# A change to a kernel

A Trainium2 kernel in Tile. Each change is traced through the code before it is run; then its result is given, and at the end why.

## The inputs

From the reference program:

~~~python
kernel_name = 'mk_metaformer_d2_conv_nhwc96_c05b38'
~~~

The reference program's inputs, by name, type and shape:

~~~text
x: float32 [8, 128, 128, 96]
L0_conv_w1: float32 [192, 96]
L0_conv_soa1_scale: float32 [1]
L0_conv_soa1_bias: float32 [1]
L0_conv_cw0: float32 [16, 9, 192, 2]
L0_conv_cw1: float32 [8, 4, 192, 2]
L0_conv_cw2: float32 [24, 13, 192, 2]
L0_conv_sp_w: float32 [48, 96]
L0_conv_bn_gamma: float32 [48]
L0_conv_bn_beta: float32 [48]
L0_conv_bn_mean: float32 [48]
L0_conv_bn_var: float32 [48]
L0_conv_fc1: float32 [36, 144]
L0_conv_mlp_scale: float32 [1]
L0_conv_mlp_bias: float32 [1]
L0_conv_fc2: float32 [576, 36]
L0_conv_w2: float32 [96, 192]
L0_ffn_W1: float32 [384, 96]
L0_ffn_b1: float32 [384]
L0_ffn_W2: float32 [96, 384]
L0_ffn_b2: float32 [96]
L1_conv_w1: float32 [192, 96]
L1_conv_soa1_scale: float32 [1]
L1_conv_soa1_bias: float32 [1]
L1_conv_cw0: float32 [16, 9, 192, 2]
L1_conv_cw1: float32 [8, 4, 192, 2]
L1_conv_cw2: float32 [24, 13, 192, 2]
L1_conv_sp_w: float32 [48, 96]
L1_conv_bn_gamma: float32 [48]
L1_conv_bn_beta: float32 [48]
L1_conv_bn_mean: float32 [48]
L1_conv_bn_var: float32 [48]
L1_conv_fc1: float32 [36, 144]
L1_conv_mlp_scale: float32 [1]
L1_conv_mlp_bias: float32 [1]
L1_conv_fc2: float32 [576, 36]
L1_conv_w2: float32 [96, 192]
L1_ffn_W1: float32 [384, 96]
L1_ffn_b1: float32 [384]
L1_ffn_W2: float32 [96, 384]
L1_ffn_b2: float32 [96]
~~~

## The kernel

This version passes the check below. Parts that the changes do not touch are left out, as marked.

~~~python
from contextlib import ExitStack
import numpy as np
import concourse.bass as bass
import concourse.tile as tile
from concourse import mybir
from concourse._compat import with_exitstack
from concourse.masks import make_identity
F32 = mybir.dt.float32
F16 = mybir.dt.float16
F8 = mybir.dt.float8e5
AF = mybir.ActivationFunctionType
ALU = mybir.AluOpType
AX = mybir.AxisListType
PSUM = bass.MemoryType.PSUM
DRAM = bass.MemoryType.DRAM
B, H, W, C = 8, 128, 128, 96
M = 2 * C
NS = 3
SC = 48
RHID = 36
HID = 4 * C
NKW = W // 2 + 1
HH = H // 2
SCALES = ((16, 9), (8, 4), (24, 13))
NHS = sum(h for h, _ in SCALES)
NWS = sum(w for _, w in SCALES)
NG = 2 * NHS
GP = 112
RG = 8
RH = RG // 2
NRG = H // RG
KC = 4
NKC = NKW // KC
PACK = NKC // 2
GK = 68
UM = 48
UN = 8
NU = NG // UN
NA, NY = 3, 3
LAG = 3
UAHEAD, UPAUSE, UEND = 3, 18, 36
EVENTS_AFTER = ("P", 9)
WE = M + SC
NORM_ACT, NORM_ACT_TAIL = (4, 5, 6, 7), (1, 3, 4, 5, 6, 7)
CAST_ACT, CAST_ACT_TAIL = (0, 1, 2), (0,)
SD_POOL_RAMP = ((0, 1),)
TICK = (
    ("P", 0, 3), ("F", 7, 1), ("S", 6, 0), ("P", 3, 1), ("S", 22, -2), ("S", 2, 1),
    ("S", 23, -2), ("P", 1, 2), ("F", 8, 1), ("S", 3, 1), ("S", 7, 0), ("F", 12, 0),
    ("F", 13, 0), ("S", 8, 0), ("S", 16, -1), ("P", 4, 1), ("P", 12, -1), ("P", 13, -1),
    ("F", 0, 2), ("S", 17, -1), ("F", 14, 0), ("N", 0, 0), ("P", 5, 0), ("S", 9, 0),
    ("F", 9, 1), ("N", 1, 0), ("S", 18, -1), ("F", 15, 0), ("P", 14, -1), ("S", 19, -1),
    ("F", 10, 1), ("S", 0, 3), ("P", 15, -1), ("N", 2, 0), ("P", 16, -1), ("S", 10, 0),
    ("F", 16, 0), ("P", 6, 0), ("S", 11, 0), ("P", 17, -1), ("P", 7, 0), ("S", 12, 0),
    ("S", 4, 1), ("F", 11, 1), ("P", 18, -1), ("P", 8, 0), ("P", 19, -1), ("P", 2, 2),
    ("F", 17, 0), ("P", 20, -1), ("S", 20, -1), ("S", 5, 1), ("F", 18, 0), ("S", 13, 0),
    ("F", 1, 2), ("P", 9, 0), ("S", 21, -1), ("P", 10, 0), ("S", 1, 2), ("F", 2, 2),
    ("F", 3, 2), ("P", 11, 0), ("S", 14, 0), ("S", 15, 0), ("F", 4, 2), ("F", 5, 2),
    ("F", 6, 2),
)
GATE = {
    1: ((19, 0), (30, 1), (41, 2), (50, 3), (55, 4), (58, 5), (63, 6)),
    2: ((3, 7), (19, 8), (27, 9), (35, 10)),
}
RISE = (
    ("F", 7, 1), ("P", 1, 2), ("P", 0, 3), ("P", 13, -1), ("U", 0, 0), ("F", 12, 0),
    ("P", 3, 1), ("P", 5, 0), ("N", 0, 0), ("U", 1, 0), ("P", 4, 1), ("F", 13, 0),
    ("U", 2, 0), ("P", 14, -1), ("P", 6, 0), ("P", 15, -1), ("F", 8, 1), ("P", 16, -1),
    ("P", 17, -1), ("F", 14, 0), ("P", 7, 0), ("P", 18, -1), ("F", 9, 1), ("P", 8, 0),
    ("F", 10, 1), ("P", 19, -1), ("P", 20, -1), ("N", 1, 0), ("F", 15, 0), ("F", 11, 1),
    ("P", 9, 0), ("F", 0, 3), ("P", 10, 0), ("P", 11, 0), ("F", 16, 0), ("F", 1, 2),
    ("F", 2, 2), ("N", 2, 0), ("F", 3, 2), ("F", 17, 0), ("P", 12, 0), ("P", 2, 2),
    ("F", 4, 2), ("F", 5, 2), ("F", 18, 0), ("F", 6, 2),
)
RISE_GATE = {
    1: ((8, 0), (25, 1), (29, 2), (37, 3), (38, 4), (42, 5), (45, 6)),
    2: ((7, 7), (24, 8), (30, 9), (32, 10)),
}
FALL = (
    ("S", 14, -1), ("F", 0, 2), ("S", 6, 0), ("F", 17, -1), ("S", 1, 1), ("S", 19, -2),
    ("S", 0, 2), ("F", 7, 1), ("S", 7, 0), ("F", 18, -1), ("F", 8, 1), ("S", 23, -3),
    ("S", 2, 1), ("S", 15, -1), ("F", 12, 0), ("S", 3, 1), ("N", 0, 0), ("S", 20, -2),
    ("S", 16, -1), ("S", 8, 0), ("S", 21, -2), ("S", 9, 0), ("S", 17, -1), ("S", 10, 0),
    ("S", 18, -1), ("F", 1, 2), ("N", 1, 0), ("F", 9, 1), ("S", 11, 0), ("S", 12, 0),
    ("F", 13, 0), ("F", 10, 1), ("S", 13, 0), ("N", 2, 0), ("F", 14, 0), ("S", 4, 1),
    ("F", 2, 2), ("F", 15, 0), ("S", 5, 1), ("F", 3, 2), ("F", 4, 2), ("F", 16, 0),
    ("S", 22, -2), ("F", 11, 1), ("F", 5, 2), ("F", 6, 2),
)
RAMP = (
    ("U", 0, 0), ("P", 0, 4), ("P", 13, 0), ("U", 1, 0), ("P", 20, -1), ("P", 7, 1),
    ("P", 1, 4), ("U", 2, 0), ("P", 3, 2), ("P", 4, 2), ("P", 8, 1), ("N", 1, -1),
    ("P", 14, 0), ("N", 0, 0), ("N", 2, -1), ("P", 2, 3), ("P", 9, 1), ("P", 10, 1),
    ("P", 15, 0), ("P", 11, 1), ("P", 16, 0), ("P", 17, 0), ("P", 18, 0), ("P", 19, 0),
    ("P", 5, 2), ("P", 12, 1), ("P", 6, 2),
)
TAIL = (
    ("N", 1, -1), ("S", 14, -2), ("S", 20, -3), ("S", 15, -2), ("S", 8, -1), ("S", 21, -3),
    ("S", 0, 2), ("S", 9, -1), ("S", 16, -2), ("S", 17, -2), ("N", 2, -1), ("S", 10, -1),
    ("S", 4, 0), ("S", 5, 0), ("S", 18, -2), ("S", 22, -3), ("S", 1, 1), ("S", 2, 1),
    ("S", 19, -2), ("S", 3, 1), ("S", 11, -1), ("N", 0, 0), ("S", 12, -1), ("S", 6, 0),
    ("S", 7, 0), ("S", 23, -3), ("S", 13, -1),
)
RAMP_BANKS = {
    "pa0": 0, "pa1": 1, "pw0": 2, "pw1": 2, "pt_a": 1, "ps_u": 0, "ps_v0": 3, "ps_v1": 4,
}
BANKS = {
    "ps_g": 4, "ph": 3, "pl": 4, "pa0": 1, "pa1": 0, "pw0": 0, "pw1": 0, "pt_a": 0,
    "pf0": 1, "pf1": 0, "py0": 2, "py1": 2, "pz0": 3, "pz1": 4, "pi0": 3, "pi1": 4,
    "ps_r0": 3, "ps_r1": 4, "pt_c": 1, "pm0": 2, "pm1": 2, "pm2": 0, "po": 1, "px": 3,
    "pg": 3,
}
RISE_BANKS = {
    "ps_g": 3, "ph": 3, "pl": 3, "pa0": 2, "pa1": 0, "pw0": 0, "pw1": 2, "pt_a": 2,
    "pf0": 0, "pf1": 2, "py0": 1, "py1": 1, "pz0": 3, "pz1": 4, "pi0": 3, "pi1": 4,
    "px": 3, "pg": 3, "ps_u": 0, "ps_v0": 3, "ps_v1": 4,
}
FALL_BANKS = {
    "pf0": 0, "pf1": 2, "py0": 1, "py1": 1, "pz0": 3, "pz1": 4, "pi0": 3, "pi1": 4,
    "ps_r0": 3, "ps_r1": 4, "pt_c": 0, "pm0": 1, "pm1": 2, "pm2": 0, "po": 2, "px": 4,
}
TAIL_BANKS = {
    "ps_r0": 3, "ps_r1": 4, "pt_c": 0, "pm0": 0, "pm1": 2, "pm2": 2, "po": 1,
}
LAYER_INS = (
    "conv_w1", "conv_soa1_scale", "conv_soa1_bias", "cw", "conv_sp_w", "conv_bn_gamma",
    "conv_bn_beta", "conv_bn_mean", "conv_bn_var", "conv_fc1", "conv_mlp_scale",
    "conv_mlp_bias", "conv_fc2", "conv_w2", "ffn_W1", "ffn_b1", "ffn_W2", "ffn_b2",
)
def _cubic(t, a=-0.75):
    t = abs(t)
    if t <= 1.0:
        return (a + 2) * t**3 - (a + 3) * t**2 + 1.0
    if t < 2.0:
        return a * t**3 - 5 * a * t**2 + 8 * a * t - 4 * a
    return 0.0
def _resize_mat(old, new):
    m = np.zeros((new, old), np.float32)
    for j in range(new):
        s = j * (old - 1) / (new - 1)
        f = int(np.floor(s))
        for k in range(-1, 3):
            m[j, min(max(f + k, 0), old - 1)] += _cubic(s - (f + k))
    return m
def _constants():
    n = np.arange(128)
# ... lines 146 to 157 left out
    for p in range(2):
        c, s = cos[:HH, p:HH:2].copy(), -sin[:HH, p:HH:2]
        two = np.full((1, HH // 2), 2.0)
        if p == 0:
# ... lines 162 to 185 left out
    for i in range(M // UM):
        rw4[32 * i : 32 * i + NWS] = rw
    made = dict(
        dft=f_w, fwd=np.stack(fwd, 1), inv=np.stack(inv, 1), idft=d, rh=rh2, rw=rw4,
        fwd0=fwd0, inv0=inv0, rh0=rh0.reshape(GP, 128),
    )
    return {k: np.ascontiguousarray(v, dtype=np.float32) for k, v in made.items()}
def _bc(ap, n):
    p, a = ap.shape
    return ap.unsqueeze(2).to_broadcast([p, a, n])
def _bc_mid(ap, n):
    p, a = ap.shape
    return ap.unsqueeze(1).to_broadcast([p, n, a])
@with_exitstack
def metaformer_kernel(ctx: ExitStack, tc: tile.TileContext, x, cst, layers, out):
    nc = tc.nc
    mm = nc.tensor.matmul
    dram = ctx.enter_context(tc.tile_pool(name="dram", bufs=1, space=DRAM))
    const = ctx.enter_context(tc.tile_pool(name="const", bufs=1))
    pp = ctx.enter_context(tc.tile_pool(name="psum", bufs=1, space=PSUM))
    banks = dict(BANKS, ps_w=3)
    on_act, on_pool = {}, {}
    def bank2(name):
        return pp.tile([128, 2, 512], F32, name=name, tag=f"d{banks[name]}")
    def bank1(name):
        return pp.tile([128, 512], F32, name=name, tag=f"s{banks[name]}")
    nc.scalar.preload_act_table_set("natural_log_exp_and_others")
    ident = const.tile([128, 128], F32, name="ident")
    make_identity(nc, ident)
    ident8 = const.tile([128, 128], F8, name="ident8")
    nc.vector.tensor_copy(ident8, ident, saturate=False)
    kt = {}
    def constants(*names):
        for k in names:
            kt[k] = const.tile(list(cst[k].shape), F32, name=f"k_{k}")
            nc.sync.dma_start(kt[k], cst[k])
    ones = const.tile([128, 1], F32, name="ones")
    nc.vector.memset(ones, 1.0)
    mid = [dram.tile([W, H, C], F32, name=f"mid{b}") for b in range(B)]
    u_d = [dram.tile([NKW, GP, M], F32, name=f"u_d{l}") for l in range(len(layers))]
    a_d = [dram.tile([128, HH, 2, M], F32, name=f"a_d{i}") for i in range(NA)]
    y_d = [dram.tile([128, HH, 2, C], F32, name=f"y_d{i}") for i in range(NY)]
    def load_filters(l, p):
        cws[l] = us.tile([128, UM, NG], F32, name="cw")
        for i in range(M // UM):
            nc.sync.dma_start(cws[l][32 * i : 32 * i + NWS], p["cw"][:, i * UM : (i + 1) * UM, :])
    def filters(i):
        l, n0 = i // NU, i % NU * UN
        pu = bank2("ps_u")
        pss = [pu[:NKW, i, : UN * UM] for i in range(2)]
        pss += [bank1(f"ps_v{i}")[:NKW, : UN * UM] for i in range(2)]
        for i in range(M // UM):
            mm(
                pss[i].rearrange("p (n m) -> p n m", m=UM),
                kt["rw"][32 * i : 32 * i + NWS],
                cws[l][32 * i : 32 * i + NWS, :, n0 : n0 + UN].rearrange("p m n -> p n m"),
                start=True,
                stop=True,
            )
        yield
        u = us.tile([NKW, UN, M], F32, name="u", bufs=3)
        uv = u.rearrange("p n (i m) -> p i n m", m=UM)
        for i, ps in enumerate(pss):
            o = ps.rearrange("p (n m) -> p n m", m=UM)
            if i < 2:
                nc.scalar.copy(uv[:, i], o)
            else:
                nc.vector.tensor_copy(uv[:, i], o)
# ... lines 254 to 258 left out
    def padding(l):
        dst = u_d[l][:, NHS:64, :].rearrange("k (a n) m -> k a (n m)", n=4)
        nc.sync.dma_start(dst, _bc_mid(pad, 4))
    K1 = C + 1
    temps = [{}, {}]
    def load(l, name, shape, view):
        temps[l][name] = us.tile(shape, F32, name=name)
        nc.sync.dma_start(temps[l][name], view)
        return temps[l][name]
    def kept(l, name, shape, dtype=F32):
        wts[l][name] = const.tile(shape, dtype, name=f"{name}_{l}")
        return wts[l][name]
    def row(v, n):
        return v.partition_broadcast(n)
    def projection_weights(l, p):
        bva = load(l, "bva", [K1, SC], row(p["conv_bn_var"], K1))
# ... lines 275 to 277 left out
        raw = us.tile([C, WE], F32, name="raw")
# ... lines 279 to 287 left out
        bns = us.tile([K1, SC], F32, name="bns")
        t0 = us.tile([K1, SC], F32, name="bn_t0")
# ... lines 290 to 298 left out
        cen = us.tile([C, C], F32, name="cen")
# ... lines 300 to 312 left out
    def other_weights(l, p):
        wt = wts[l]
        fc1g = load(l, "fc1g", [C, RHID], p["conv_fc1"][:C, :])
        fc1s = us.tile([2 * SC, RHID], F32, name="fc1s")
# ... lines 317 to 376 left out
    xTs = [const.tile([C + 1, RG, 128], F32, name=f"xT{i}") for i in range(2)]
    for t in xTs:
        nc.vector.memset(t[C:], 1.0)
    rwT = const.tile([C, 2, 128], F32, name="rwT")
    nc.vector.memset(rwT, 0.0)
    eps = const.tile([128, 2, RG], F32, name="eps")
    for i, e in enumerate((1e-6, 1e-5)):
        nc.vector.memset(eps[:, i], e)
    ab = ctx.enter_context(tc.tile_pool(name="ab", bufs=2))
    early = ExitStack()
    us = early.enter_context(tc.tile_pool(name="us", bufs=1))
    pad = us.tile([NKW, 4 * M], F32, name="pad")
    nc.gpsimd.memset(pad, 0.0)
    def rows(ap, g, s):
        v = ap.rearrange("(a w) (s h) c -> w a s h c", a=2, s=2)
        return v[:, :, s, g * RH : (g + 1) * RH, :]
    def pixel_rows(ap, g, p, a):
        v = ap.rearrange("(a w) (s h) c -> w a s (h c)", a=2, s=2)
        h = g * RH + 2 * p
        return v[:, a, :, h * C : (h + 2) * C]
    class Norms:
        def __init__(self):
            self.st, self.slots = None, []
        def stats(self, slot, xt):
            if self.st is None:
                self.st = ab.tile([128, 2, RG, 6], F32, name="st")
            for j in range(RG):
                nc.vector.bn_stats(self.st[:, slot, j, :], xt[:, j, :])
            self.slots.append(slot)
            return self
        def steps(self):
            if not self.slots:
                yield from [None] * 3
                return
            sl = slice(min(self.slots), max(self.slots) + 1)
            def new(name):
                return ab.tile([128, 2, RG], F32, name=f"n_{name}")
# ... lines 414 to 417 left out
            sm = ab.tile([128, 2, RG, 2], F32, name="n_sm")
# ... lines 419 to 437 left out
        def __init__(self, l, b):
            self.l, self.b, self.wt = l, b, wts[l]
            self.n = l * B + b
            self.src = x[b] if l == 0 else mid[b]
            self.dst = out[b] if l == len(layers) - 1 else mid[b]
            self.a, self.y = a_d[self.n % NA], y_d[self.n % NY]
    def pixels(jb, g):
        wt = jb.wt
        xt = ab.tile([128, 2, 2, 2 * C], F32, name="xt", bufs=3)
        for p in range(2):
            for a in range(2):
                nc.sync.dma_start(xt[64 * p : 64 * p + 64, a], pixel_rows(jb.src, g, p, a))
        yield
        if g == 0:
            jb.gs = ab.tile([C, NRG], F32, name="gs")
            jb.acc = ab.tile([128, 4, SC], F32, name="acc")
        xt = xt.rearrange("p a s (j c) -> p (a s j) c", c=C)
        nm = norms[-1].stats(0, xt)
        yield
        rs = nm.rs[:, 0]
        xn = ab.tile([128, RG, C], F32, name="xn_a")
        nc.gpsimd.tensor_tensor(xn, xt, _bc(rs, C), ALU.mult)
        yield
        pt = bank2("pt_a").rearrange("p a (r t) -> p (a r) t", t=128)[:C]
        for j in range(RG):
            nc.tensor.transpose(pt[:, j, :], xn[:, j, :], ident)
        yield
        xT = xTs[g % 2]
        nc.scalar.activation(xT[:C], pt, AF.Copy, accum_out=jb.gs[:, g : g + 1])
        yield
        sds = []
        for j in range(2):
            pw = bank2(f"pw{j}")[:, :, : 2 * WE]
            for a in range(2):
                for i in range(2):
                    o = pw[:, a, i * WE : (i + 1) * WE]
                    mm(o, xT[:, 4 * a + 2 * i + j, :], wt["w1"], start=True, stop=True)
            yield
            r = ab.tile([128, 2, 2, WE], F32, name="r")
            nc.scalar.activation(r.rearrange("p a s c -> p a (s c)"), pw, AF.Relu)
            yield
            xs = ab.tile([128, 2, 2, M], F32, name="xs")
            nc.scalar.activation(xs, r[:, :, :, :M], AF.Square)
            yield
            rc = r[:, :, :, M:].rearrange("p a s c -> p (a s) c")
            if g == 0 and j == 0:
                nc.gpsimd.tensor_copy(jb.acc, rc)
            else:
                nc.gpsimd.tensor_tensor(jb.acc, jb.acc, rc, ALU.add)
            yield
            sd = ab.tile([128, 2, 2, M], F32, name="sd")
            for e, op in enumerate((ALU.add, ALU.subtract)):
                on = nc.gpsimd if (j, e) in on_pool["sd"] else nc.vector
                on.tensor_tensor(sd[:, e], xs[:, 0], xs[:, 1], op)
            sds.append(sd)
            yield
        pas = []
        for j, sd in enumerate(sds):
            pa = bank2(f"pa{j}")[:, :, : 2 * M]
            for p in range(2):
                for e in range(2):
                    mm(
                        pa[64 * e : 64 * e + 64, p].rearrange("q (s m) -> q s m", m=M),
                        wt["dft"][64 * p : 64 * p + 64, 64 * e : 64 * e + 64],
                        sd[64 * p : 64 * p + 64, e],
                        start=True,
                        stop=True,
                    )
            pas.append(pa.rearrange("q p (s m) -> q p s m", m=M))
            yield
        at = ab.tile([128, RH, 2, M], F32, name="at")
        av = at.rearrange("q (p j) e m -> q p j e m", j=2)
        for j, pa in enumerate(pas):
            lo = ab.tile([128, 2, M], F32, name="lo")
            nc.scalar.copy(lo, pa[:, :, 1, :])
            yield
            nc.vector.tensor_tensor(av[:, :, j, 0, :], pa[:, :, 0, :], lo, ALU.add)
            nc.vector.tensor_tensor(av[:, :, j, 1, :], pa[:, :, 0, :], lo, ALU.subtract)
            if j == 0:
                yield
        nc.sync.dma_start(jb.a[:, g * RH : (g + 1) * RH], at)
        yield
    def gate(jb):
        wt = jb.wt
        gsum = ab.tile([C, 1], F32, name="gsum", bufs=1)
        nc.vector.tensor_reduce(gsum, jb.gs, AX.X, ALU.add)
        sacc = ab.tile([128, 2, SC], F32, name="sacc", bufs=1)
        nc.vector.tensor_tensor(sacc, jb.acc[:, :2], jb.acc[:, 2:], ALU.add)
        yield
        ps = bank1("ps_g")[: 2 * SC, 0:1]
        mm(ps, sacc.rearrange("p r s -> p (r s)"), ones, start=True, stop=True)
        yield
        ssum = ab.tile([2 * SC, 1], F32, name="ssum", bufs=1)
        nc.vector.tensor_copy(ssum, ps)
        yield
        ph = bank1("ph")[:GK, 0:1]
        mm(ph, wt["fc1g"], gsum, start=True, stop=False)
        mm(ph, wt["fc1s"], ssum, start=False, stop=True)
        yield
        hr = ab.tile([GK, 1], F32, name="hr", bufs=1)
        hm = ab.tile([GK, 1], F32, name="hm", bufs=1)
# ... lines 539 to 542 left out
        pl = bank1("pl")[:C, : 2 * NS]
        for u in range(2):
            for s in range(NS):
                at = s * M + u * C
                mm(
                    pl[:, u * NS + s : u * NS + s + 1], wt["fc2"][:, at : at + C], hm,
                    start=True, stop=True,
                )
        yield
        lv = pl.rearrange("p (u s) -> p u s", s=NS)
        mx = ab.tile([C, 2], F32, name="mx", bufs=1)
        lg = ab.tile([C, 2, NS], F32, name="lg", bufs=1)
# ... lines 555 to 562 left out
        h0 = 0
        for s, (h, _) in enumerate(SCALES):
            to = rwT.rearrange("p u (r h) -> p u r h", r=2)[:, :, :, h0 : h0 + h]
            r, d = (
# ... lines 567 to 570 left out
        yield
        pg = bank1("pg")[:GP, :M]
        for u in range(2):
            nc.tensor.transpose(pg[:, u * C : (u + 1) * C], rwT[:, u, :GP], ident[:C, :C])
        yield
        rw = ab.tile([GP, M], F32, name="rw")
        nc.scalar.copy(rw, pg)
        jb.rw = rw
        yield
    def chunk(k):
        p0, c = (64, k) if k < PACK else (0, k - PACK)
        return k * KC, p0 + c * KC
    def frequencies(jb, k):
        wt = jb.wt
        k0, re = chunk(k)
        im, packed = re + 32, k == PACK
        n = KC + packed
        al = ab.tile([128, 2, KC, M], F32, name="al")
        ut = ab.tile([GP, KC + 1, M], F32, name="ut")
        av = jb.a.rearrange("k h e m -> h e k m")
        for p, first in enumerate((re, im)):
            for e in range(2):
                nc.sync.dma_start(al[64 * p : 64 * p + 64, e], av[:, e, first : first + KC])
        ud = u_d[jb.l].rearrange("k n m -> n k m")
        nc.sync.dma_start(ut[:, 1:], ud[:, k0 : k0 + KC])
        if packed:
            nc.sync.dma_start(ut[:, :1], ud[:, NKW - 1 :])
        yield
        nc.gpsimd.tensor_tensor(ut[:, -n:], ut[:, -n:], _bc_mid(jb.rw, n), ALU.mult)
        if packed:
            nc.vector.tensor_scalar(al[:HH, 0, 0, :], al[:HH, 0, 0, :], wt["dc"], None, ALU.add)
        yield
        alf = al.rearrange("p e k m -> p e (k m)")
        utf = ut.rearrange("p k m -> p (k m)")
        def filter_mm(j):
            pf = bank2(f"pf{j // 2}")
            for t in range(1 if packed and j == 0 else 0, 3):
                c0 = (j + 1) * M + 128 * t
                for i in range(2):
                    mm(
                        pf[:, i, t * 128 : (t + 1) * 128],
                        utf[64 * i : 64 * i + NHS, c0 : c0 + 128],
                        kt["rh"][64 * i : 64 * i + NHS, :],
                        start=True,
                        stop=True,
                    )
            return pf
        def filter_mm_packed():
            px = bank1("px").rearrange("p (t f) -> p t f", t=2)
            for t in range(2):
                pv = px[:, t, :256].rearrange("p (i b k) -> p i b k", b=2, k=HH // 2)
                for b in range(2):
                    c0 = (1 - b) * M + 128 * t
                    mm(
                        pv[:, :, b, :], utf[:, c0 : c0 + 128],
                        kt["rh0"].rearrange("p (i k) -> p i k", k=HH // 2),
                        start=True, stop=True,
                    )
            return px
        def fft_mm(j):
            py = bank2(f"py{j // 2}").rearrange("p a (b e k) -> p (a b) e k", e=2, k=128)
            pack = packed and j == 0
            for t in (0, 2, 1) if pack else range(3):
                c0 = j * M + 128 * t
                for e in range(2):
# ... lines 636 to 638 left out
                        parts = [(0, 64, f0), (64, 128, fe)]
                    for p0, p1, f in parts:
                        mm(py[p0:p1, t, e, :], alf[:, e, c0 + p0 : c0 + p1], f, start=True, stop=True)
            return py.rearrange("p t e (r k) -> p (t e) r k", k=HH)[:, :6]
        def filter_out(pf, px=None):
            cf = ab.tile([128, 2, 3, 128], F32, name="cf")
            pv = pf[:, :, : 3 * 128].rearrange("p r (t f) -> p r t f", f=128)
            if px is None:
                nc.scalar.copy(cf, pv)
                return cf
            xv = px[:, :, :256].rearrange("p t (r f) -> p r t f", f=128)
            nc.scalar.copy(cf[:, :, 0, :], xv[:, :, 0])
            nc.scalar.copy(cf[:64, :, 1, :], xv[:64, :, 1])
            nc.scalar.copy(cf[64:, :, 1, :], pv[64:, :, 1, :])
            nc.scalar.copy(cf[:, :, 2, :], pv[:, :, 2, :])
            return cf
        def products(yv, cf, pack):
            pr = ab.tile([128, 2, 6, 2, HH], F32, name="pr")
            cr, ci = (
                cf[:, i].rearrange("p t f -> p (t f)").rearrange("p (t k) -> p t k", k=HH)
                for i in range(2)
            )
            p0, p1 = pr[:, 0], pr[:, 1]
            crb = cr.unsqueeze(2).to_broadcast([128, 6, 2, HH])
            nc.vector.tensor_tensor(p0, yv, crb, ALU.mult)
            nc.vector.scalar_tensor_tensor(
                p1[:, :, 0, :], yv[:, :, 1, :], -1.0, ci, ALU.mult, ALU.mult
            )
            nc.vector.tensor_tensor(p1[:, :, 1, :], yv[:, :, 0, :], ci, ALU.mult)
            if pack:
                for q, te in ((slice(0, 64), slice(0, 3, 2)), (slice(64, 128), slice(0, 1))):
                    nc.vector.tensor_tensor(
                        p0[q, te, 1, :: HH // 2], yv[q, te, 1, :: HH // 2],
                        ci[q, te, :: HH // 2], ALU.mult,
                    )
            return pr
        def filtered(pr, pack):
            if pack:
                for q, te in ((slice(0, 64), slice(0, 3, 2)), (slice(64, 128), slice(0, 1))):
                    nc.gpsimd.memset(pr[q, 1, te, :, :: HH // 2], 0.0)
            xf = ab.tile([128, 3, 2, 128], F32, name="xf", bufs=3)
            nc.gpsimd.tensor_tensor(
                xf.rearrange("p t e f -> p (t e) f"),
                pr[:, 0].rearrange("p t r k -> p t (r k)"),
                pr[:, 1].rearrange("p t r k -> p t (r k)"),
                ALU.add,
            )
            return xf
        pf0 = filter_mm(0)
        yield
        pf1 = filter_mm(2)
        yield
        px = filter_mm_packed() if packed else None
        yield
        py0 = fft_mm(0)
        yield
        cf0 = filter_out(pf0, px)
        yield
        cf1 = filter_out(pf1)
        yield
        pr0 = products(py0, cf0, packed)
        yield
        xfs = [filtered(pr0, packed)]
        yield
        py1 = fft_mm(2)
        yield
        pr1 = products(py1, cf1, False)
        yield
        xfs.append(filtered(pr1, False))
        yield
        pz = [
            bank1(f"pz{t}")[:, : 4 * C].rearrange("p (j e c) -> p j e c", j=2, e=2)
            for t in range(2)
        ]
        for j, xf in enumerate(xfs):
            for e in range(2):
                for t in range(2):
# ... lines 716 to 729 left out
        zt = ab.tile([128, 2, KC * C], F32, name="zt")
# ... lines 731 to 742 left out
        yo = ab.tile([128, KC * C], F32, name="yo")
        nc.scalar.copy(yo, pi[0][:, : KC * C])
        yield
        yt = ab.tile([128, KC, 2, C], F32, name="yt")
        for s, op in enumerate((ALU.add, ALU.subtract)):
            nc.vector.tensor_tensor(
                yt[:, :, s, :],
# ... lines 750 to 752 left out
            )
        yv = jb.y.rearrange("k h s c -> h k (s c)")
        yi = yt.rearrange("p k s c -> p k (s c)")
        for p, first in enumerate((re, im)):
            nc.sync.dma_start(yv[:, first : first + KC], yi[64 * p : 64 * p + 64])
        yield
    pools = []
    def tokens(jb, g):
        wt = jb.wt
        v = pools[0].tile([128, RH, 2, C], F32, name="v", bufs=3)
        nc.sync.dma_start(v, jb.y[:, g * RH : (g + 1) * RH])
        xr = pools[0].tile([128, 2, RH, C], F32, name="xr", bufs=5)
        for s in range(2):
            nc.sync.dma_start(xr[64 * s : 64 * s + 64], rows(jb.src, g, s))
        yield
        pr = [bank1(f"ps_r{p}")[:, : RH * C] for p in range(2)]
        for p in range(2):
            for s in range(2):
                q = slice(64 * p, 64 * p + 64)
                mm(
                    pr[p][64 * s : 64 * s + 64].rearrange("p (h c) -> p h c", c=C),
                    kt["idft"][q],
                    v[q, :, s, :],
                    start=True,
                    stop=True,
                )
        yield
        xv = xr.rearrange("p a h c -> p a (h c)")
        nc.vector.tensor_tensor(xv, _bc_mid(pr[0], 2), xv, ALU.add)
        for a, op in enumerate((ALU.add, ALU.subtract)):
            nc.vector.tensor_tensor(xv[:, a], xv[:, a], pr[1], op)
        yield
# ... lines 785 to 787 left out
        xn = pools[0].tile([128, RG, C], F8, name="xn_c")
        for h in range(2):
            for j in range(RH * h, RH * h + RH):
                if j in on_act["norm"]:
                    nc.scalar.activation(
                        xn[:, j, :], x8[:, j, :], AF.Identity,
                        bias=nm.nb[:, 1, j : j + 1], scale=nm.rs[:, 1, j : j + 1],
                        saturate=False,
                    )
                else:
                    nc.vector.tensor_scalar(
                        xn[:, j, :], x8[:, j, :], nm.rs[:, 1, j : j + 1], nm.nb[:, 1, j : j + 1],
                        ALU.mult, ALU.add, saturate=False,
                    )
            yield
        pt = bank2("pt_c")[:C]
        for j in range(RG):
            o = pt[:, j // 4, (j % 4) * 128 : (j % 4 + 1) * 128]
            mm(o, xn[:, j, :], ident8, start=True, stop=True)
        yield
        xq = pools[0].tile([C, 2, 512], F8, name="xq")
        nc.scalar.activation(xq, pt, AF.Copy, saturate=False)
        yield
        h8 = pools[0].tile([128, 3, 1024], F8, name="h8")
        for k in range(3):
            pm = bank2(f"pm{k}")
            fk = wt["f1_q"][:, k * 128 : (k + 1) * 128]
            for s in range(2):
                mm(pm[:, s, :], fk, xq[:, s, :], start=True, stop=True)
            yield
            y16 = pools[0].tile([128, 2, 512], F16, name="y16", bufs=3)
            nc.scalar.copy(y16, pm)
            yield
            a16 = pools[0].tile([128, 2, 512], F16, name="a16", bufs=3)
            nc.vector.tensor_scalar(a16, y16, wt["b1"][:, k : k + 1], 0.0, ALU.add, ALU.max)
            yield
            hk = h8[:, k, :].rearrange("p (a b) -> p a b", a=2)
            if k in on_act["cast"]:
                nc.scalar.activation(hk, a16, AF.Copy, saturate=False)
            else:
                nc.gpsimd.tensor_copy(hk, a16, saturate=False)
            yield
        po = bank2("po")
        for j in range(RG):
            for k in range(3):
                mm(
                    po[:, j // 4, (j % 4) * C : (j % 4 + 1) * C],
                    h8[:, k, j * 128 : (j + 1) * 128],
                    wt["f2_q"][:, k, :],
# ... lines 837 to 840 left out
        o16 = pools[0].tile([128, RG, C], F16, name="o16")
        ov, pv = o16.rearrange("p (a b) c -> p a (b c)", a=2), po[:, :, : RH * C]
        if on_act["out"]:
            nc.scalar.copy(ov, pv)
        else:
            nc.vector.tensor_copy(ov, pv)
        yield
        nc.vector.tensor_tensor(o16, o16, _bc_mid(wt["b2"], RG), ALU.add)
        yield
        y = pools[0].tile([128, 2, RH, C], F32, name="y")
        nc.gpsimd.tensor_tensor(y.rearrange("p s h c -> p (s h) c"), x8, o16, ALU.add)
        for s in range(2):
            nc.sync.dma_start(rows(jb.dst, g, s), y[64 * s : 64 * s + 64])
        yield
    stages = {"P": pixels, "F": frequencies, "S": tokens}
    offset = {"P": 0, "F": NRG + LAG, "S": 2 * (NRG + LAG)}
    def group(i):
        i -= UAHEAD
        return min(i, NU - 1) if i < UPAUSE else min(i - UPAUSE + NU, 2 * NU - 1)
    jobs = [Job(l, b) for l in range(len(layers)) for b in range(B)]
    first, behind = max(a for _, _, a in RAMP), -min(a for _, _, a in TAIL)
    at, given, norms = {}, {}, []
    on_act.update(norm=NORM_ACT, cast=CAST_ACT, out=True)
    on_pool.update(sd=SD_POOL_RAMP)
    n = NRG * len(jobs)
    def advance(stage, step, last):
        for i in range(given.get((stage, step), 0), last + 1):
            if (stage, i) not in at:
# ... lines 869 to 874 left out
                else:
                    at[stage, i] = stages[stage](jobs[i // NRG], i % NRG)
            next(at[stage, i])
            given[stage, step] = i + 1
    offset["N"], offset["U"] = -first, 0
    with tc.manual_schedule():
# ... lines 881 to 885 left out
        for t in range(-first, n + offset["S"] + behind + 1):
# ... lines 887 to 900 left out
            if t == UEND:
                padding(1)
                early.close()
                pools.append(ctx.enter_context(tc.tile_pool(name="sb", bufs=2)))
# ... lines 905 to 918 left out
def kernel(**inputs):
# ... lines 920 to 923 left out
    def give(name, a):
        a = np.ascontiguousarray(a)
        arrays[f"in_{name}_dram"] = a
        dt = mybir.dt.from_np(a.dtype)
        return nc.dram_tensor(f"in_{name}_dram", a.shape, dt, kind="ExternalInput").ap()
# ... lines 929 to 946 left out
    out = nc.dram_tensor("out_0_dram", (B, W, H, C), F32, kind="ExternalOutput").ap()
# ... lines 948 to 952 left out
~~~

## The check

Each version is built for the chip and then run in the instruction-level simulator with its race detector on. The run must end, and the outputs must be finite and agree with the reference within bounds. A version can fail by a data race, a semaphore race, a deadlock, NaN or inf, wrong values, a read of memory that it has not written, or a refusal by the build. The simulator fills memory that was never written with NaN and refuses most reads of bytes that still belong to an earlier tile. Tile gives a tile its slot at its first write; tiles of one tag take their slots in the order in which the code first writes them, while other ready work may be reordered; a deadlock over slots is found when the kernel is built.

## Change 1, to the kernel above

~~~diff
--- before.py
+++ after.py
@@ -45,81 +45,86 @@
 CAST_ACT, CAST_ACT_TAIL = (0, 1, 2), (0,)
 SD_POOL_RAMP = ((0, 1),)
 TICK = (
-    ("P", 0, 3), ("F", 7, 1), ("S", 6, 0), ("P", 3, 1), ("S", 22, -2), ("S", 2, 1),
-    ("S", 23, -2), ("P", 1, 2), ("F", 8, 1), ("S", 3, 1), ("S", 7, 0), ("F", 12, 0),
-    ("F", 13, 0), ("S", 8, 0), ("S", 16, -1), ("P", 4, 1), ("P", 12, -1), ("P", 13, -1),
-    ("F", 0, 2), ("S", 17, -1), ("F", 14, 0), ("N", 0, 0), ("P", 5, 0), ("S", 9, 0),
-    ("F", 9, 1), ("N", 1, 0), ("S", 18, -1), ("F", 15, 0), ("P", 14, -1), ("S", 19, -1),
-    ("F", 10, 1), ("S", 0, 3), ("P", 15, -1), ("N", 2, 0), ("P", 16, -1), ("S", 10, 0),
-    ("F", 16, 0), ("P", 6, 0), ("S", 11, 0), ("P", 17, -1), ("P", 7, 0), ("S", 12, 0),
-    ("S", 4, 1), ("F", 11, 1), ("P", 18, -1), ("P", 8, 0), ("P", 19, -1), ("P", 2, 2),
-    ("F", 17, 0), ("P", 20, -1), ("S", 20, -1), ("S", 5, 1), ("F", 18, 0), ("S", 13, 0),
-    ("F", 1, 2), ("P", 9, 0), ("S", 21, -1), ("P", 10, 0), ("S", 1, 2), ("F", 2, 2),
-    ("F", 3, 2), ("P", 11, 0), ("S", 14, 0), ("S", 15, 0), ("F", 4, 2), ("F", 5, 2),
-    ("F", 6, 2),
+    ("P", 0, 3), ("P", 1, 2), ("F", 0, 1), ("F", 1, 1), ("S", 0, 2), ("S", 1, 1),
+    ("S", 2, 1), ("S", 3, 1), ("N", 0, 0), ("N", 1, 0), ("N", 2, 0), ("P", 2, 1),
+    ("P", 3, 0), ("P", 4, 0), ("P", 5, 0), ("P", 6, 0), ("P", 7, 0), ("P", 8, 0),
+    ("P", 9, 0), ("P", 10, 0), ("P", 11, 0), ("P", 12, 0), ("P", 13, 0), ("P", 14, 0),
+    ("P", 15, 0), ("P", 16, 0), ("P", 17, 0), ("P", 18, 0), ("P", 19, 0), ("P", 20, 0),
+    ("F", 2, 0), ("F", 3, 0), ("F", 4, 0), ("F", 5, 0), ("F", 6, 0), ("F", 7, 0),
+    ("F", 8, 0), ("F", 9, 0), ("F", 10, 0), ("F", 11, 0), ("F", 12, 0), ("F", 13, 0),
+    ("F", 14, 0), ("F", 15, 0), ("F", 16, 0), ("F", 17, 0), ("F", 18, 0), ("S", 4, 0),
+    ("S", 5, 0), ("S", 6, 0), ("S", 7, 0), ("S", 8, 0), ("S", 9, 0), ("S", 10, 0),
+    ("S", 11, 0), ("S", 12, 0), ("S", 13, 0), ("S", 14, 0), ("S", 15, 0), ("S", 16, 0),
+    ("S", 17, 0), ("S", 18, 0), ("S", 19, 0), ("S", 20, 0), ("S", 21, 0), ("S", 22, 0),
+    ("S", 23, 0),
 )
 GATE = {
-    1: ((19, 0), (30, 1), (41, 2), (50, 3), (55, 4), (58, 5), (63, 6)),
-    2: ((3, 7), (19, 8), (27, 9), (35, 10)),
+    1: ((0, 0), (0, 1), (0, 2), (0, 3), (0, 4), (0, 5), (0, 6)),
+    2: ((0, 7), (0, 8), (0, 9), (0, 10)),
 }
 RISE = (
-    ("F", 7, 1), ("P", 1, 2), ("P", 0, 3), ("P", 13, -1), ("U", 0, 0), ("F", 12, 0),
-    ("P", 3, 1), ("P", 5, 0), ("N", 0, 0), ("U", 1, 0), ("P", 4, 1), ("F", 13, 0),
-    ("U", 2, 0), ("P", 14, -1), ("P", 6, 0), ("P", 15, -1), ("F", 8, 1), ("P", 16, -1),
-    ("P", 17, -1), ("F", 14, 0), ("P", 7, 0), ("P", 18, -1), ("F", 9, 1), ("P", 8, 0),
-    ("F", 10, 1), ("P", 19, -1), ("P", 20, -1), ("N", 1, 0), ("F", 15, 0), ("F", 11, 1),
-    ("P", 9, 0), ("F", 0, 3), ("P", 10, 0), ("P", 11, 0), ("F", 16, 0), ("F", 1, 2),
-    ("F", 2, 2), ("N", 2, 0), ("F", 3, 2), ("F", 17, 0), ("P", 12, 0), ("P", 2, 2),
-    ("F", 4, 2), ("F", 5, 2), ("F", 18, 0), ("F", 6, 2),
+    ("P", 0, 3), ("P", 1, 2), ("F", 0, 1), ("F", 1, 1), ("N", 0, 0), ("N", 1, 0),
+    ("N", 2, 0), ("P", 2, 1), ("P", 3, 0), ("P", 4, 0), ("P", 5, 0), ("P", 6, 0),
+    ("P", 7, 0), ("P", 8, 0), ("P", 9, 0), ("P", 10, 0), ("P", 11, 0), ("P", 12, 0),
+    ("P", 13, 0), ("P", 14, 0), ("P", 15, 0), ("P", 16, 0), ("P", 17, 0), ("P", 18, 0),
+    ("P", 19, 0), ("P", 20, 0), ("U", 0, 0), ("U", 1, 0), ("U", 2, 0), ("F", 2, 0),
+    ("F", 3, 0), ("F", 4, 0), ("F", 5, 0), ("F", 6, 0), ("F", 7, 0), ("F", 8, 0),
+    ("F", 9, 0), ("F", 10, 0), ("F", 11, 0), ("F", 12, 0), ("F", 13, 0), ("F", 14, 0),
+    ("F", 15, 0), ("F", 16, 0), ("F", 17, 0), ("F", 18, 0),
 )
 RISE_GATE = {
-    1: ((8, 0), (25, 1), (29, 2), (37, 3), (38, 4), (42, 5), (45, 6)),
-    2: ((7, 7), (24, 8), (30, 9), (32, 10)),
+    1: ((0, 0), (0, 1), (0, 2), (0, 3), (0, 4), (0, 5), (0, 6)),
+    2: ((0, 7), (0, 8), (0, 9), (0, 10)),
 }
 FALL = (
-    ("S", 14, -1), ("F", 0, 2), ("S", 6, 0), ("F", 17, -1), ("S", 1, 1), ("S", 19, -2),
-    ("S", 0, 2), ("F", 7, 1), ("S", 7, 0), ("F", 18, -1), ("F", 8, 1), ("S", 23, -3),
-    ("S", 2, 1), ("S", 15, -1), ("F", 12, 0), ("S", 3, 1), ("N", 0, 0), ("S", 20, -2),
-    ("S", 16, -1), ("S", 8, 0), ("S", 21, -2), ("S", 9, 0), ("S", 17, -1), ("S", 10, 0),
-    ("S", 18, -1), ("F", 1, 2), ("N", 1, 0), ("F", 9, 1), ("S", 11, 0), ("S", 12, 0),
-    ("F", 13, 0), ("F", 10, 1), ("S", 13, 0), ("N", 2, 0), ("F", 14, 0), ("S", 4, 1),
-    ("F", 2, 2), ("F", 15, 0), ("S", 5, 1), ("F", 3, 2), ("F", 4, 2), ("F", 16, 0),
-    ("S", 22, -2), ("F", 11, 1), ("F", 5, 2), ("F", 6, 2),
+    ("F", 0, 1), ("F", 1, 1), ("S", 0, 2), ("S", 1, 1), ("S", 2, 1), ("S", 3, 1),
+    ("N", 0, 0), ("N", 1, 0), ("N", 2, 0), ("F", 2, 0), ("F", 3, 0), ("F", 4, 0),
+    ("F", 5, 0), ("F", 6, 0), ("F", 7, 0), ("F", 8, 0), ("F", 9, 0), ("F", 10, 0),
+    ("F", 11, 0), ("F", 12, 0), ("F", 13, 0), ("F", 14, 0), ("F", 15, 0), ("F", 16, 0),
+    ("F", 17, 0), ("F", 18, 0), ("S", 4, 0), ("S", 5, 0), ("S", 6, 0), ("S", 7, 0),
+    ("S", 8, 0), ("S", 9, 0), ("S", 10, 0), ("S", 11, 0), ("S", 12, 0), ("S", 13, 0),
+    ("S", 14, 0), ("S", 15, 0), ("S", 16, 0), ("S", 17, 0), ("S", 18, 0), ("S", 19, 0),
+    ("S", 20, 0), ("S", 21, 0), ("S", 22, 0), ("S", 23, 0),
 )
 RAMP = (
-    ("U", 0, 0), ("P", 0, 4), ("P", 13, 0), ("U", 1, 0), ("P", 20, -1), ("P", 7, 1),
-    ("P", 1, 4), ("U", 2, 0), ("P", 3, 2), ("P", 4, 2), ("P", 8, 1), ("N", 1, -1),
-    ("P", 14, 0), ("N", 0, 0), ("N", 2, -1), ("P", 2, 3), ("P", 9, 1), ("P", 10, 1),
-    ("P", 15, 0), ("P", 11, 1), ("P", 16, 0), ("P", 17, 0), ("P", 18, 0), ("P", 19, 0),
-    ("P", 5, 2), ("P", 12, 1), ("P", 6, 2),
+    ("P", 0, 4), ("P", 1, 4), ("N", 0, 0), ("N", 1, -1), ("N", 2, -1), ("P", 2, 3),
+    ("P", 3, 2), ("P", 4, 2), ("P", 5, 2), ("P", 6, 2), ("P", 7, 2), ("P", 8, 2),
+    ("P", 9, 2), ("P", 10, 2), ("P", 11, 2), ("P", 12, 2), ("P", 13, 2), ("P", 14, 2),
+    ("P", 15, 2), ("P", 16, 2), ("P", 17, 2), ("P", 18, 2), ("P", 19, 2), ("P", 20, 2),
+    ("U", 0, 0), ("U", 1, 0), ("U", 2, 0),
 )
 TAIL = (
-    ("N", 1, -1), ("S", 14, -2), ("S", 20, -3), ("S", 15, -2), ("S", 8, -1), ("S", 21, -3),
-    ("S", 0, 2), ("S", 9, -1), ("S", 16, -2), ("S", 17, -2), ("N", 2, -1), ("S", 10, -1),
-    ("S", 4, 0), ("S", 5, 0), ("S", 18, -2), ("S", 22, -3), ("S", 1, 1), ("S", 2, 1),
-    ("S", 19, -2), ("S", 3, 1), ("S", 11, -1), ("N", 0, 0), ("S", 12, -1), ("S", 6, 0),
-    ("S", 7, 0), ("S", 23, -3), ("S", 13, -1),
+    ("S", 0, 2), ("S", 1, 1), ("S", 2, 1), ("S", 3, 1), ("N", 0, 0), ("N", 1, 0),
+    ("N", 2, 0), ("S", 4, 0), ("S", 5, 0), ("S", 6, 0), ("S", 7, 0), ("S", 8, 0),
+    ("S", 9, 0), ("S", 10, 0), ("S", 11, 0), ("S", 12, 0), ("S", 13, 0), ("S", 14, 0),
+    ("S", 15, 0), ("S", 16, 0), ("S", 17, 0), ("S", 18, 0), ("S", 19, 0), ("S", 20, 0),
+    ("S", 21, 0), ("S", 22, 0), ("S", 23, 0),
 )
 RAMP_BANKS = {
-    "pa0": 0, "pa1": 1, "pw0": 2, "pw1": 2, "pt_a": 1, "ps_u": 0, "ps_v0": 3, "ps_v1": 4,
+    "pa0": 0, "pa1": 1, "pw0a": 2, "pw0b": 3, "pw1a": 2, "pw1b": 3, "pt_aa": 4, "pt_ab": 5,
+    "ps_u": 0, "ps_v0": 2, "ps_v1": 3,
 }
 BANKS = {
-    "ps_g": 4, "ph": 3, "pl": 4, "pa0": 1, "pa1": 0, "pw0": 0, "pw1": 0, "pt_a": 0,
-    "pf0": 1, "pf1": 0, "py0": 2, "py1": 2, "pz0": 3, "pz1": 4, "pi0": 3, "pi1": 4,
-    "ps_r0": 3, "ps_r1": 4, "pt_c": 1, "pm0": 2, "pm1": 2, "pm2": 0, "po": 1, "px": 3,
-    "pg": 3,
+    "ps_g": 3, "ph": 2, "pl": 3, "pa0": 1, "pa1": 0, "pw0a": 2, "pw0b": 3, "pw1a": 2,
+    "pw1b": 3, "pt_aa": 2, "pt_ab": 3, "pf0a": 4, "pf0b": 5, "pf1a": 2, "pf1b": 3, "py0": 0,
+    "py1": 0, "pz0": 4, "pz1": 5, "pi0": 2, "pi1": 3, "ps_r0": 2, "ps_r1": 3, "pt_ca": 4,
+    "pt_cb": 5, "pm0a": 2, "pm0b": 3, "pm1a": 2, "pm1b": 3, "pm2a": 2, "pm2b": 3, "po": 1,
+    "px": 0, "pg": 2,
 }
 RISE_BANKS = {
-    "ps_g": 3, "ph": 3, "pl": 3, "pa0": 2, "pa1": 0, "pw0": 0, "pw1": 2, "pt_a": 2,
-    "pf0": 0, "pf1": 2, "py0": 1, "py1": 1, "pz0": 3, "pz1": 4, "pi0": 3, "pi1": 4,
-    "px": 3, "pg": 3, "ps_u": 0, "ps_v0": 3, "ps_v1": 4,
+    "ps_g": 2, "ph": 2, "pl": 2, "pa0": 0, "pa1": 0, "pw0a": 2, "pw0b": 3, "pw1a": 2,
+    "pw1b": 3, "pt_aa": 2, "pt_ab": 3, "pf0a": 2, "pf0b": 3, "pf1a": 2, "pf1b": 3, "py0": 1,
+    "py1": 1, "pz0": 4, "pz1": 5, "pi0": 2, "pi1": 3, "px": 0, "pg": 2, "ps_u": 0,
+    "ps_v0": 2, "ps_v1": 3,
 }
 FALL_BANKS = {
-    "pf0": 0, "pf1": 2, "py0": 1, "py1": 1, "pz0": 3, "pz1": 4, "pi0": 3, "pi1": 4,
-    "ps_r0": 3, "ps_r1": 4, "pt_c": 0, "pm0": 1, "pm1": 2, "pm2": 0, "po": 2, "px": 4,
+    "pf0a": 2, "pf0b": 3, "pf1a": 2, "pf1b": 3, "py0": 1, "py1": 1, "pz0": 4, "pz1": 5,
+    "pi0": 2, "pi1": 3, "ps_r0": 2, "ps_r1": 3, "pt_ca": 2, "pt_cb": 3, "pm0a": 4, "pm0b": 5,
+    "pm1a": 2, "pm1b": 3, "pm2a": 2, "pm2b": 3, "po": 0, "px": 0,
 }
 TAIL_BANKS = {
-    "ps_r0": 3, "ps_r1": 4, "pt_c": 0, "pm0": 0, "pm1": 2, "pm2": 2, "po": 1,
+    "ps_r0": 2, "ps_r1": 3, "pt_ca": 2, "pt_cb": 3, "pm0a": 2, "pm0b": 3, "pm1a": 2, "pm1b": 3,
+    "pm2a": 2, "pm2b": 3, "po": 1,
 }
 LAYER_INS = (
     "conv_w1", "conv_soa1_scale", "conv_soa1_bias", "cw", "conv_sp_w", "conv_bn_gamma",
@@ -203,12 +208,14 @@
     dram = ctx.enter_context(tc.tile_pool(name="dram", bufs=1, space=DRAM))
     const = ctx.enter_context(tc.tile_pool(name="const", bufs=1))
     pp = ctx.enter_context(tc.tile_pool(name="psum", bufs=1, space=PSUM))
-    banks = dict(BANKS, ps_w=3)
+    banks = dict(BANKS, ps_w=2)
     on_act, on_pool = {}, {}
     def bank2(name):
         return pp.tile([128, 2, 512], F32, name=name, tag=f"d{banks[name]}")
     def bank1(name):
         return pp.tile([128, 512], F32, name=name, tag=f"s{banks[name]}")
+    def halves(name):
+        return [bank1(f"{name}{h}") for h in "ab"]
     nc.scalar.preload_act_table_set("natural_log_exp_and_others")
     ident = const.tile([128, 128], F32, name="ident")
     make_identity(nc, ident)
@@ -449,7 +456,7 @@
                 nc.sync.dma_start(xt[64 * p : 64 * p + 64, a], pixel_rows(jb.src, g, p, a))
         yield
         if g == 0:
-            jb.gs = ab.tile([C, NRG], F32, name="gs")
+            jb.gs = ab.tile([C, 2 * NRG], F32, name="gs")
             jb.acc = ab.tile([128, 4, SC], F32, name="acc")
         xt = xt.rearrange("p a s (j c) -> p (a s j) c", c=C)
         nm = norms[-1].stats(0, xt)
@@ -458,23 +465,28 @@
         xn = ab.tile([128, RG, C], F32, name="xn_a")
         nc.gpsimd.tensor_tensor(xn, xt, _bc(rs, C), ALU.mult)
         yield
-        pt = bank2("pt_a").rearrange("p a (r t) -> p (a r) t", t=128)[:C]
+        pts = [i.rearrange("p (r t) -> p r t", t=128)[:C] for i in halves("pt_a")]
         for j in range(RG):
-            nc.tensor.transpose(pt[:, j, :], xn[:, j, :], ident)
+            nc.tensor.transpose(pts[j // 4][:, j % 4, :], xn[:, j, :], ident)
         yield
         xT = xTs[g % 2]
-        nc.scalar.activation(xT[:C], pt, AF.Copy, accum_out=jb.gs[:, g : g + 1])
+        for a, pt in enumerate(pts):
+            nc.scalar.activation(
+                xT[:C, 4 * a : 4 * a + 4], pt, AF.Copy,
+                accum_out=jb.gs[:, 2 * g + a : 2 * g + a + 1],
+            )
         yield
         sds = []
         for j in range(2):
-            pw = bank2(f"pw{j}")[:, :, : 2 * WE]
-            for a in range(2):
+            pws = [i[:, : 2 * WE] for i in halves(f"pw{j}")]
+            for a, pw in enumerate(pws):
                 for i in range(2):
-                    o = pw[:, a, i * WE : (i + 1) * WE]
+                    o = pw[:, i * WE : (i + 1) * WE]
                     mm(o, xT[:, 4 * a + 2 * i + j, :], wt["w1"], start=True, stop=True)
             yield
             r = ab.tile([128, 2, 2, WE], F32, name="r")
-            nc.scalar.activation(r.rearrange("p a s c -> p a (s c)"), pw, AF.Relu)
+            for a, pw in enumerate(pws):
+                nc.scalar.activation(r[:, a].rearrange("p s c -> p (s c)"), pw, AF.Relu)
             yield
             xs = ab.tile([128, 2, 2, M], F32, name="xs")
             nc.scalar.activation(xs, r[:, :, :, :M], AF.Square)
@@ -603,12 +615,12 @@
         alf = al.rearrange("p e k m -> p e (k m)")
         utf = ut.rearrange("p k m -> p (k m)")
         def filter_mm(j):
-            pf = bank2(f"pf{j // 2}")
+            pf = halves(f"pf{j // 2}")
             for t in range(1 if packed and j == 0 else 0, 3):
                 c0 = (j + 1) * M + 128 * t
                 for i in range(2):
                     mm(
-                        pf[:, i, t * 128 : (t + 1) * 128],
+                        pf[i][:, t * 128 : (t + 1) * 128],
                         utf[64 * i : 64 * i + NHS, c0 : c0 + 128],
                         kt["rh"][64 * i : 64 * i + NHS, :],
                         start=True,
@@ -616,7 +628,7 @@
                     )
             return pf
         def filter_mm_packed():
-            px = bank1("px").rearrange("p (t f) -> p t f", t=2)
+            px = bank2("px")[:, 0, :].rearrange("p (t f) -> p t f", t=2)
             for t in range(2):
                 pv = px[:, t, :256].rearrange("p (i b k) -> p i b k", b=2, k=HH // 2)
                 for b in range(2):
@@ -642,15 +654,17 @@
             return py.rearrange("p t e (r k) -> p (t e) r k", k=HH)[:, :6]
         def filter_out(pf, px=None):
             cf = ab.tile([128, 2, 3, 128], F32, name="cf")
-            pv = pf[:, :, : 3 * 128].rearrange("p r (t f) -> p r t f", f=128)
+            pv = [i[:, : 3 * 128].rearrange("p (t f) -> p t f", f=128) for i in pf]
             if px is None:
-                nc.scalar.copy(cf, pv)
+                for r in range(2):
+                    nc.scalar.copy(cf[:, r], pv[r])
                 return cf
             xv = px[:, :, :256].rearrange("p t (r f) -> p r t f", f=128)
             nc.scalar.copy(cf[:, :, 0, :], xv[:, :, 0])
             nc.scalar.copy(cf[:64, :, 1, :], xv[:64, :, 1])
-            nc.scalar.copy(cf[64:, :, 1, :], pv[64:, :, 1, :])
-            nc.scalar.copy(cf[:, :, 2, :], pv[:, :, 2, :])
+            for r in range(2):
+                nc.scalar.copy(cf[64:, r, 1, :], pv[r][64:, 1, :])
+                nc.scalar.copy(cf[:, r, 2, :], pv[r][:, 2, :])
             return cf
         def products(yv, cf, pack):
             pr = ab.tile([128, 2, 6, 2, HH], F32, name="pr")
@@ -800,23 +814,25 @@
                         ALU.mult, ALU.add, saturate=False,
                     )
             yield
-        pt = bank2("pt_c")[:C]
+        pts = [i[:C] for i in halves("pt_c")]
         for j in range(RG):
-            o = pt[:, j // 4, (j % 4) * 128 : (j % 4 + 1) * 128]
+            o = pts[j // 4][:, (j % 4) * 128 : (j % 4 + 1) * 128]
             mm(o, xn[:, j, :], ident8, start=True, stop=True)
         yield
         xq = pools[0].tile([C, 2, 512], F8, name="xq")
-        nc.scalar.activation(xq, pt, AF.Copy, saturate=False)
+        for a, pt in enumerate(pts):
+            nc.scalar.activation(xq[:, a], pt, AF.Copy, saturate=False)
         yield
         h8 = pools[0].tile([128, 3, 1024], F8, name="h8")
         for k in range(3):
-            pm = bank2(f"pm{k}")
+            pm = halves(f"pm{k}")
             fk = wt["f1_q"][:, k * 128 : (k + 1) * 128]
             for s in range(2):
-                mm(pm[:, s, :], fk, xq[:, s, :], start=True, stop=True)
+                mm(pm[s], fk, xq[:, s, :], start=True, stop=True)
             yield
             y16 = pools[0].tile([128, 2, 512], F16, name="y16", bufs=3)
-            nc.scalar.copy(y16, pm)
+            for s in range(2):
+                nc.scalar.copy(y16[:, s], pm[s])
             yield
             a16 = pools[0].tile([128, 2, 512], F16, name="a16", bufs=3)
             nc.vector.tensor_scalar(a16, y16, wt["b1"][:, k : k + 1], 0.0, ALU.add, ALU.max)
~~~

### Trace

1. Inventory, in diff order.
- `TICK`, `RISE`, `FALL`, `RAMP`, `TAIL`: almost every step in plain order, mostly with shift 0 (2 in `RAMP`).
- `GATE`, `RISE_GATE`: all gate steps at position 0.
- Bank tables: two-bank tags d0, d1 and one-bank tags s2..s5; `ps_w` goes from 3 to 2.
- `halves(name)`: two `bank1` tiles named `…a` and `…b`.
- `gs`: `[C, 2 * NRG]`, 32 columns.
- `pt_a`, `pw*`, `pf*`, `pt_c`, `pm*`: split into halves, each ScalarE evacuation split in two.
- `px`: first bank of a `bank2` tile, tag d0.

2. PSUM capacity. Before: d0, d1, d2 (6 banks) and s3, s4 (2), which is 8. After: d0, d1 (4) and s2, s3, s4, s5 (4), again 8. `pp` has `bufs=1`. Two-bank users: `pa*`, `py*`, `po`, `px`, `ps_u`. All of them have 0 or 1 in every printed table. One-bank users have 2..5. `pi*` and `ps_w` are used in unprinted lines. Their values suit `bank1`, and no d2 tag appears among the printed uses.

3. Shapes and operands. Transpose j=7 goes to `pts[1][:, 3, :]`, columns 384..511 of one bank. `pw` holds 2*WE = 2*240 = 480 columns, under 512. `pf[i]` takes columns 0..383. `pm[s]` is 512 columns. `px` is `[128, 512]` seen as t=2 by 256, the same view as before. `xq[:, a]` is `[96, 512]` against `pt` `[96, 512]`. Each output stays within one bank, and ScalarE may read PSUM. Shapes hold.

4. Does every `gs` column get written before the reduce? For g=0 the columns are 0 and 1, for g=7 they are 14 and 15, for g=15 they are 30 and 31. `tensor_reduce(gsum, jb.gs, AX.X, ...)` sums all 32, the same total as before.

5. Do the new shifts overrun `xt` (bufs=3)? At tick t, `("P", 0, 3)` starts xt(t+3), while xt(t+2) awaits stats and `("P", 2, 1)` still reads xt(t+1). Three are live, and xt(t) was last read at tick t-1. It fits exactly.

6. Norm values. `("P", 1, 2)` gives stats for t+2 before N steps 0..2 in the same tick, and `P 2` handles t+1, whose stats and N steps ran a tick earlier. Two generations of `rs` are live with a pool default of 2. In `RAMP`, N steps 1 and 2 lag by one, P step 1 is at 4 and P step 2 at 3, after N, so the values exist. Parts of `steps` and `advance` are left out.

7. F inputs. `("F", 0, 1)` and `("F", 1, 1)` hold al(t+1) beside al(t): two slots, two tiles. The first F step 0 of job 0 is at about tick 18, while P chunk 15 ends by tick 15. `jb.a` is complete. The gate ends in tick 2 of the next period at position 0, ahead of `F 1` at position 3, if the unprinted loop fires gates as their positions state.

8. PSUM order inside one P chunk in `RISE_BANKS`: pa0 and pa1 are both d0. The pa1 matmuls are written before the readers of pa0 (`nc.scalar.copy(lo, pa[:, :, 1, :])` and two vector ops). pa1 must take the slot after those readers. Do the readers need pa1? For j=0 they need only pa0, so PE waits while ScalarE and VectorE proceed. By engine order alone this is no cycle; a scheduler that holds to global code order would already stop here.

9. `px` and `py0` in `BANKS`: both d0. Step 5 (`fft_mm(0)`) needs the slot, and `filter_out(pf0, px)` at step 6 reads px. The reader needs px and pf0, both written earlier on PE, and nothing of py0. Again a stall by engine order and not a cycle.

10. `pf0` and `pf1` in `RISE_BANKS`: pf0a and pf1a are s2, pf0b and pf1b are s3. In `frequencies`, step 2 writes pf0, step 3 `pf1 = filter_mm(2)`, step 4 `px`, step 6 `cf0 = filter_out(pf0, px)`. For k=0 (not packed) `cf0` needs only pf0: ScalarE copies `pv[0]`, `pv[1]`, s2 and s3 are released, and pf1 proceeds.

11. Same code for the packed chunk, k == PACK. NKW=65, NKC=16, PACK=8. F starts at tick 19, so k=8 falls near tick 27, before S's offset of 38, in the `RISE` span by the look of the tables.
- PE order: pf0 matmuls, pf1 matmuls, px matmuls.
- pf1 needs s2 and s3, hence the last read of pf0a and pf0b.
- Those reads are `nc.scalar.copy(cf[64:, r, 1, :], pv[r][64:, 1, :])` and `nc.scalar.copy(cf[:, r, 2, :], pv[r][:, 2, :])`.
- On ScalarE they stand behind `nc.scalar.copy(cf[:, :, 0, :], xv[:, :, 0])`, which reads px.
- px is written on PE behind pf1.

The ring is pf1 → release of pf0 → ScalarE copy of px → px matmuls → pf1. The Trainium skill's PSUM page says that matmuls start and complete in program order and that ScalarE's queue is strict FIFO, so neither queue can step around its blocked head.

12. Could the build place px before pf1? px's tag d0 differs from s2 and s3, so ordinary reordering could lift the px matmuls past pf1. The loop runs under `with tc.manual_schedule():`, whose purpose is to keep the written order. If so, the ring is closed. Its exact rule is not printed, and this is the remaining doubt. The old tables never met the question: pf0 was d0 and pf1 d2 in `RISE_BANKS` and `FALL_BANKS`, d1 and d0 in `BANKS`.

13. `FALL_BANKS` repeats it: pf0 and pf1 both on s2/s3, with px on d0. `BANKS` is free of it: pf0 is s4/s5 and pf1 is s2/s3.

14. S stage. pm0, pm1 and pm2 on 2/3 are each copied to `y16` before the next write. pt_c is read before pm0. `ps_r*` is read before the next user. xr (bufs=5) with `S 0` at shift 2 keeps three live. No ring here.

15. Weighing. Shapes, values, capacity and rotations hold by the printed lines. The shared slot of pf0 and pf1 in the packed chunk, with px between pf1 and pf0's readers, forms a circular wait whenever written order is kept per engine, and a stricter global order fails even earlier at pa0/pa1. The forecast is a slot deadlock, most likely found at build. It would pass only if the builder moved px ahead of pf1.

Verdict before the run: it deadlocks (chance of passing: 27 in 100).

### Result

The version deadlocked.

~~~text
DeadlockException: Deadlock detected!
Tile pf1a_3995 (needed by I-3997, InstMatmult from kernel.py::622) is waiting for a slot of tag 's2' of pool 'psum' (bufs=1); all of that tag's slots are held by pf0a_3989.
If the tiles on a line above must be live at the same time, raise bufs= for their tag or give some of them another tag.
  line 964, in kernel: with tile.TileContext(nc) as tc:
~~~

## Trying a fix

Step 11 found this ring. `pf0a` holds `s2`, and the `pf1a` matmul I-3997 waits. If tiles and instructions share one numbering, 3989 to 3995 leaves room for `pf0b` and four matmuls, the packed count. Step 13's `FALL_BANKS` repeats it; `BANKS` already separates the pairs.

~~~diff
--- before.py
+++ after.py
@@ -114,10 +114,10 @@
 RISE_BANKS = {
     "ps_g": 2, "ph": 2, "pl": 2, "pa0": 0, "pa1": 0, "pw0a": 2, "pw0b": 3, "pw1a": 2,
-    "pw1b": 3, "pt_aa": 2, "pt_ab": 3, "pf0a": 2, "pf0b": 3, "pf1a": 2, "pf1b": 3, "py0": 1,
+    "pw1b": 3, "pt_aa": 2, "pt_ab": 3, "pf0a": 4, "pf0b": 5, "pf1a": 2, "pf1b": 3, "py0": 1,
     "py1": 1, "pz0": 4, "pz1": 5, "pi0": 2, "pi1": 3, "px": 0, "pg": 2, "ps_u": 0,
     "ps_v0": 2, "ps_v1": 3,
 }
 FALL_BANKS = {
-    "pf0a": 2, "pf0b": 3, "pf1a": 2, "pf1b": 3, "py0": 1, "py1": 1, "pz0": 4, "pz1": 5,
+    "pf0a": 4, "pf0b": 5, "pf1a": 2, "pf1b": 3, "py0": 1, "py1": 1, "pz0": 4, "pz1": 5,
     "pi0": 2, "pi1": 3, "ps_r0": 2, "ps_r1": 3, "pt_ca": 2, "pt_cb": 3, "pm0a": 4, "pm0b": 5,
     "pm1a": 2, "pm1b": 3, "pm2a": 2, "pm2b": 3, "po": 0, "px": 0,
~~~

With `pf0` on `s4`/`s5` in both tables, `pf1` and then `px` can be written before `filter_out(pf0, px)` reads, so the ring opens. The tags and the eight banks stay the same. `pz0`/`pz1` reuse `s4`/`s5` only after `cf0` is copied, and `pm0` in `FALL_BANKS` is read within its own stage. The risk left is a later fault in the new orders or in lines left out, which the build's stop may have hidden. Chance of passing: 77 in 100.

The patched version passed the check.

The run confirms that the two tables build and agree with the reference in the simulator; the patched version was not run on a chip. It cures the fault: `pf1` no longer needs a slot that `pf0` holds. The chunk's `pf0` now shares `s4`/`s5` with `pz0`/`pz1` and, in `FALL_BANKS`, with `pm0`. The `RISE_BANKS` hunk was not run alone, so the need of the `FALL_BANKS` hunk is not proven.

## Why change 1 failed

With `bufs=1`, a tile may take its tag only after the last read of the tile that holds it. If that read queues behind a read of something the producing engine writes after the waiting tile, neither of the two engines can move past that point. That a tile takes its slot at its first write is stated by the check, and that it waits for the tile holding the slot is shown by the message; that the builder keeps each engine's written order here is inferred from `tc.manual_schedule()` and borne out by the failure. Before the change, `RISE_BANKS` and `FALL_BANKS` kept pf0 on d0 and pf1 on d2.

On a chip. The build stops while the instructions are being ordered, so no program exists and nothing reaches a chip.

The trace in hindsight. The forecast was right, and step 11 decided it. At least two claims are false. Step 14 puts pm0, pm1 and pm2 on 2/3, but `FALL_BANKS` has `"pm0a": 4, "pm0b": 5`; its conclusion does not depend on this. Step 15 says "It would pass only if the builder moved px ahead of pf1". Moving ScalarE's four pf0 copies ahead of its two px copies would open the ring too, since they write disjoint parts of `cf`. The failure settles the doubt in step 12: the builder did not lift px past pf1. The patched version bears out step 8: it passes with pa0 and pa1 both on d0 in `RISE_BANKS`, so that pair is a stall by engine order and not a cycle, and the stricter global order that steps 8 and 15 kept open is not in force. Steps 6 and 7 leaned on left-out code, `steps`, `advance` and the gate loop. Steps 11 and 12 guessed when each table applies and what the manual schedule means.

To carry over. When bank tables are redrawn over `bufs=1` PSUM tags, walk the special branch too: if two tiles share a tag, check that the first tile's readers do not queue behind a read of, or any other wait for, something that the producing engine does after it writes the second tile.
